# A change to a kernel

A Trainium2 kernel in raw Bass. Each change is traced through the code before it is run; then its result is given, and at the end why.

## The inputs

From the reference program:

~~~python
kernel_name = 'mk_flamingo_gated_d4_seqx_r8_41e615'
~~~

The reference program's inputs, by name, type and shape:

~~~text
x: float32 [4, 256, 256]
ctx_1024: float32 [4, 256, 128]
fside_BxSx2_0: float32 [4, 256, 2]
fside_BxS2xS2_0: float32 [4, 256, 256]
g_xattn: float32 [4]
g_ffn: float32 [4]
L0_xattn_in_proj_w: float32 [256, 128]
L0_xattn_conv_w: float32 [256, 4]
L0_xattn_conv_b: float32 [256]
L0_xattn_x_proj_w: float32 [40, 256]
L0_xattn_dt_proj_w: float32 [256, 8]
L0_xattn_dt_proj_b: float32 [256]
L0_xattn_A_log: float32 [256, 16]
L0_xattn_D: float32 [256]
L0_ffn_A: float32 [8, 64, 256]
L0_ffn_B: float32 [8, 256, 64]
L0_ffn_Wr: float32 [8, 256]
L0_ffn_br: float32 [8]
L1_xattn_Wq: float32 [256, 2048]
L1_xattn_Wk: float32 [128, 2048]
L1_xattn_Wv: float32 [128, 2048]
L1_xattn_Wo: float32 [2048, 256]
L1_xattn_gq: float32 [128]
L1_xattn_gk: float32 [128]
L1_ffn_w_gate: float32 [1024, 256]
L1_ffn_w_up: float32 [1024, 256]
L1_ffn_w_down: float32 [256, 1024]
L2_xattn_Wq: float32 [256, 256]
L2_xattn_Wkv: float32 [128, 512]
L2_xattn_Wout: float32 [256, 256]
L2_xattn_bout: float32 [256]
L2_ffn_gate_w: float32 [8, 256]
L2_ffn_w_up: float32 [8, 1024, 256]
L2_ffn_w_down: float32 [8, 256, 512]
L3_ffn_gate_w: float32 [256, 768]
L3_ffn_up_w: float32 [256, 768]
L3_ffn_down_w: float32 [768, 256]
L3_ffn_gate_scale: float32 [768]
L3_ffn_up_scale: float32 [768]
L3_ffn_down_scale: float32 [256]
~~~

## The kernel

This version passes the check below. Parts that the changes do not touch are left out, as marked.

~~~python
from contextlib import ExitStack
import numpy as np
import concourse.bass as bass
from concourse import mybir
ALU = mybir.AluOpType
ACT = mybir.ActivationFunctionType
AX = mybir.AxisListType
F32 = mybir.dt.float32
BF16 = mybir.dt.bfloat16
F16 = mybir.dt.float16
P = 128
NB, SEQ, DM = 4, 256, 256
NT = NB * SEQ // P
# ... lines 14 to 25 left out
def await_count(engine, semaphore, value):
    if isinstance(value, int) and value <= 0:
        return
    engine.wait_ge(semaphore, value)
# ... lines 30 to 33 left out
        self.X = sb("X", [P, NT, DM])
# ... lines 35 to 44 left out
        self.bank = ctx.enter_context(nc.psum_tensor("bank", [P, 8, HALF], F32))
# ... lines 46 to 79 left out
class Stage:
    def __init__(self, core, name):
        self.core, self.nc, self.name = core, core.nc, name
# ... lines 83 to 97 left out
    def sem(self, name):
        self.core.semaphores.append(self.nc.alloc_semaphore(name=f"{self.name}_{name}"))
        return self.core.semaphores[-1]
# ... lines 101 to 135 left out
    def norm_bring(self, act):
        c = self.core
        for h in range(2):
            act.wait_ge(self.turned, 4 * (h + 1))
            for k in range(DC):
                act.copy(c.xnT[:, k, h * HALF:(h + 1) * HALF], c.bank[:, 2 * k + h, :]).then_inc(self.xnT_ready, 1)
# ... lines 142 to 153 left out
def stage_ssm(core):
# ... lines 155 to 161 left out
    with core.stage("ssm") as s:
# ... lines 163 to 192 left out
        S = {n: s.sem(n) for n in names}
        b_in = [s.sem(f"b_in{r}") for r in range(NROW)]
        bank = core.bank
# ... lines 196 to 199 left out
        with nc.Block() as block:
# ... lines 201 to 304 left out
            def _(act):
# ... lines 306 to 317 left out
                act.copy(w_xT[:, :], bank[0:DR, 4, 0:CC * P]).then_inc(S["w_xT_ready"], 1)
                act.wait_ge(S["chained"], 1)
                act.copy(w_c[:, :, :], bank[:, 5, :].rearrange("p (k n) -> p k n", k=CC)).then_inc(S["w_c_ready"], 1)
                input_of(0)
                act.wait_ge(S["s_s"], 16)
                act.copy(select[:, :], select_in[:, :]).then_inc(S["select_ready"], 1)
# ... lines 324 to 345 left out
                act.copy(two(x_rows[:, :]), bank[0:2 * NS, 4:6, :]).then_inc(S["rows_ready"], 1)
# ... lines 347 to 495 left out
def stage_lora_moe(core):
# ... lines 497 to 500 left out
    with core.stage("lora") as s:
# ... lines 502 to 518 left out
        core.vo_in = s.sem("vo_in")
# ... lines 520 to 522 left out
        h_done, masked, h_turned, hT_ready, out_done, added = (s.sem(n) for n in (
            "h_done", "masked", "h_turned", "hT_ready", "out_done", "added"))
        bank = core.bank
        lgp = bank[:, 4, 0:2 * P].rearrange("p (h j r) -> p j h r", h=2, j=4)[:, :, :, 0:NE]
        gate = core.gates[:, 4:5]
        with nc.Block() as block:
# ... lines 529 to 548 left out
            def _(pe):
# ... lines 550 to 572 left out
                def out(t):
                    pe.wait_ge(hT_ready, t + 1)
                    if t >= 2:
                        pe.wait_ge(added, t - 1)
# ... lines 577 to 579 left out
                    last.then_inc(out_done, 1)
# ... lines 581 to 599 left out
            def _(act):
# ... lines 601 to 613 left out
                act.copy(l_rows[:, :], bank[:, 7, 0:SEQ]).then_inc(l_brought, 1)
                act.wait_ge(shifted, 1)
                act.activation(e8[:, :, :], lg[:, :, :], ACT.Exp).then_inc(exps, 1)
                for t in range(NT):
                    act.wait_ge(h_turned, t + 1)
                    if t >= 2:
                        act.wait_ge(out_done, t - 1)
                    act.copy(hmT[:, t % 2, :, :], bank[:, 2 + t % 2, :]).then_inc(hT_ready, 1)
# ... lines 622 to 649 left out
            def _(dve):
# ... lines 651 to 671 left out
                def add(t):
                    dve.wait_ge(out_done, t + 1)
                    dve.scalar_tensor_tensor(core.X[:, t, :], bank[:, 5 + t % 2, 0:DM], gate, core.X[:, t, :],
                                             ALU.mult, ALU.add).then_inc(added, 1)
# ... lines 676 to 720 left out
def stage_attention_16(core):
    nc, d = core.nc, core.dram
    NH, HD = 16, 128
# ... lines 724 to 727 left out
    with core.stage("a16") as s:
# ... lines 729 to 752 left out
        names = ("backs", "wq_hi", "wq_split", "xn_hi", "xn_split", "c_hi", "c_split", "wk_split", "vo_topped", "vo_sum", "vo_step", "vo_scaled", "vo_hi_ready", "vo_split",
                 "gain_done", "k_done", "k_squared", "k_brought", "k_sums", "k_logs", "k_rows", "k_spread", "key_ready", "vo_done", "vo_ready",
                 "added", "q_done", "q_squared", "q_ready", "q_sums", "q_logs", "q_rows", "q_turned", "q_factors", "s_done", "top", "bias_ready",
                 "exp_done", "inv_ready", "p_ready", "p_turned", "hi_ready", "pT_ready", "mix_done", "mix_hi_ready", "mix_ready", "out_done", "rounded", "tern_done")
        S = {n: s.sem(n) for n in names}
        bank = core.bank
# ... lines 759 to 770 left out
        with nc.Block() as block:
# ... lines 772 to 785 left out
            def _(pe):
# ... lines 787 to 910 left out
                def out(n, m, j):
# ... lines 912 to 915 left out
                    if first and n == NH:
                        pe.wait_ge(S["added"], j + 1)
# ... lines 918 to 923 left out
                    last.then_inc(S["out_done"], 1)
# ... lines 925 to 978 left out
            def _(act):
                def bring_vo(g):
                    act.wait_ge(S["vo_done"], g + 1)
                    act.copy(wvo[:, 2 * g:2 * g + 2, :], bank[:, VO_BANK[g % 4], :].rearrange("p (k n) -> p k n", k=2)
# ... lines 983 to 1061 left out
                def mix_high(n, j):
                    i = 2 * n + j
                    act.wait_ge(S["mix_done"], i + 1)
                    await_count(act, S["out_done"], 2 * n + (j - 1))
# ... lines 1066 to 1148 left out
            def _(dve):
# ... lines 1150 to 1256 left out
                def mix_low(n, j):
                    i = 2 * n + j
                    dve.wait_ge(S["mix_hi_ready"], i + 1)
                    await_count(dve, S["out_done"], 2 * n + (j - 1))
                    dve.scalar_tensor_tensor(mix_half[:, 1, j, :], bank[:, 5, 0:SEQ], 1.0 / P_SCALE, mix_half[:, 0, j, :],
                                             ALU.mult, ALU.subtract).then_inc(S["mix_ready"], 1)
                def add(m, j):
                    dve.wait_ge(S["vo_step"], 9)
                    dve.wait_ge(S["out_done"], 2 * NH * (m + 1) - 1 + j)
                    for q in range(2):
                        t = 4 * m + 2 * j + q
                        last = dve.scalar_tensor_tensor(core.X[:, t, :], bank[:, j, q * DM:(q + 1) * DM], out_back[:, 0:1],
                                                        core.X[:, t, :], ALU.mult, ALU.add)
                    last.then_inc(S["added"], 1)
                def first_unit():
                    top(0, 0)
                    factor(0, 0)
                    scale_top(0, 0, 0)
                    top(0, 1)
                    scale_top(0, 0, 1)
                    scale_keys(PAIRS - 1, 0)
                    invert(0, 0)
                    scale_keys(PAIRS - 1, 1)
                    vo_low(2)
                    invert(0, 1)
                    for j in range(2, 4):
                        scale_keys(PAIRS - 1, j)
                    bring(0, 0)
                    query_low(2, 0)
                def unit(n, p, later=True):
                    top(n, 0)
                    factor(n, p)
                    scale_top(n, p, 0)
                    mix_low(n - 1, 0)
                    bring(n - 1, 1)
                    if isinstance(n, int) and n == NH + 1:
                        add(0, 1)
                    invert(n, 0)
                    top(n, 1)
                    scale_top(n, p, 1)
                    mix_low(n - 1, 1)
                    if isinstance(n, int) and n == 1:
                        vo_low(3)
                    invert(n, 1)
                    bring(n, 0)
                    if later:
                        query_low(n + 2, p)
                first_unit()
                unit(1, 1)
                with dve.Fori(1, NH // 2) as i:
                    for p in range(2):
                        unit(2 * i + p, p)
                unit(NH, 0)
                add(0, 0)
                unit(NH + 1, 1)
                with dve.Fori(NH // 2 + 1, NH - 1) as i:
                    for p in range(2):
                        unit(2 * i + p, p)
                unit(2 * NH - 2, 0, later=False)
                unit(2 * NH - 1, 1, later=False)
                mix_low(2 * NH - 1, 0)
                bring(2 * NH - 1, 1)
                mix_low(2 * NH - 1, 1)
                for j in range(2):
                    add(1, j)
def stage_bitnet(core):
    nc, d = core.nc, core.dram
    FF = 1024
    FC = FF // P
    QMAX = 128.0
    EPS = 1e-5
    NW = DC * FF
    with core.stage("bit") as s:
        tern, wback = core.tern, core.wback
        w_gate, w_up = (tern[i][:, :].rearrange("p (c f) -> p c f", c=DC) for i in range(2))
        w_down = tern[2][:, :].rearrange("p (c f) -> p c f", c=FC)
        hadamard = s.sb("hadamard", [P, 3, P])
        amax, qscale, back, gback, uback = (s.sb(n, [P, NT]) for n in ("amax", "qscale", "back", "gback", "uback"))
        shifted = s.sb("shifted", [P, 2, DM])
        xq = s.sb("xq", [P, NT, DM], BF16)
        xqT = s.sb("xqT", [P, DC, NTOK], BF16)
        silu, up = s.sb("silu", [P, 2, HALF]), s.sb("up", [P, 2, HALF])
        inter = s.sb("inter", [P, 2, HALF])
        interT = s.sb("interT", [P, 2, HALF])
        fly = s.sb("fly", [P, 2, FF])
        fly2 = s.sb("fly2", [P, HALF])
        amax2, qscale2, back2 = (s.sb(n, [P, NT]) for n in ("amax2", "qscale2", "back2"))
        out_scale = s.sb("out_scale", [P, 1])
        fq = s.sb("fq", [P, 2, FF], BF16)
        fqT = s.sb("fqT", [P, 2, FC, P], BF16)
        consts, step = s.sem("consts"), s.sem("step")
        xq_scaled, xq_shifted = s.sem("xq_scaled"), s.sem("xq_shifted")
        xq_ready, xq_turned, xqT_ready = (s.sem(n) for n in ("xq_ready", "xq_turned", "xqT_ready"))
        gate_up, silu_done, inter_ready, inter_turned, interT_ready = (s.sem(n) for n in (
            "gate_up", "silu_done", "inter_ready", "inter_turned", "interT_ready"))
        negated = s.sem("negated")
# ... lines 1353 to 1358 stand in the diff
        XQ_BANK = (5, 7)
        with nc.Block() as block:
            @block.sync
            def _(sp):
                for k in range(2):
                    sp.dma_start(hadamard[:, k, :], d["hadamard"]).then_inc(consts, 16)
            @block.tensor
            def _(pe):
                def turn_xq(t):
                    pe.wait_ge(xq_ready, t + 1)
                    await_count(pe, xqT_ready, t - 1)
                    for c in range(DC):
                        last = pe.transpose(half_bf(XQ_BANK[t % 2])[:, c * P:(c + 1) * P], xq[:, t, c * P:(c + 1) * P],
                                            core.identh[:, :])
                    last.then_inc(xq_turned, 1)
                def gate_and_up(n):
                    t, h = n // 2, n % 2
                    pe.wait_ge(xqT_ready, t + 1)
                    await_count(pe, silu_done, n)
                    await_count(pe, up_done, n)
                    for k, w in enumerate((w_gate, w_up)):
                        for c in range(DC):
                            last = pe.matmul(bank[:, k, :], xqT[:, c, t * P:(t + 1) * P],
                                             w[:, c, h * HALF:(h + 1) * HALF], start=c == 0, stop=c == DC - 1)
                    last.then_inc(gate_up, 1)
                def turn(n):
                    pe.wait_ge(inter_ready, n + 1)
                    if n >= 1:
                        pe.wait_ge(interT_ready, n)
                    for j in range(4):
                        last = pe.transpose(bank[:, 2, j * P:(j + 1) * P], inter[:, n % 2, j * P:(j + 1) * P],
                                            core.ident[:, :])
                    last.then_inc(inter_turned, 1)
                def transform(n):
                    t, h = n // 2, n % 2
                    pe.wait_ge(interT_ready, n + 1)
                    await_count(pe, h_read if h else h_copied, t)
                    for j in range(4):
                        last = pe.matmul(bank[:, 3 + h, j // 2 * 2 * P:(j // 2 + 1) * 2 * P],
                                         interT[:, n % 2, j * P:(j + 1) * P],
                                         hadamard[:, j % 2:j % 2 + 2, :].rearrange("p k n -> p (k n)"),
                                         start=j % 2 == 0, stop=j % 2 == 1)
                    last.then_inc(h_done, 1)
                def turn_fq(t):
                    pe.wait_ge(fq_ready, t + 1)
# ... lines 1404 to 1417 stand in the diff
                turn_xq(1)
                gate_and_up(0)
                turn_xq(2)
                turn_xq(3)
                gate_and_up(1)
                pe.wait_ge(negated, 1)
                for n in range(2 * NT):
                    turn(n)
                    if n + 2 < 2 * NT:
                        gate_and_up(n + 2)
                    if n % 2 == 0 and n >= 6:
                        down(n // 2 - 3)
                    transform(n)
                    if n in (2, 3):
                        turn_xq(2 * n)
                        turn_xq(2 * n + 1)
                    if n % 2 == 1 and n >= 5:
                        turn_fq(n // 2 - 2)
                down(NT - 3)
                for t in (NT - 2, NT - 1):
                    turn_fq(t)
                    down(t)
            @block.scalar
            def _(act):
                s.norm_root(act)
                act.preload_act_table_set("silu_and_others")
                def bring_xq(t):
                    act.wait_ge(xq_turned, t + 1)
                    act.copy(xqT[:, :, t * P:(t + 1) * P], half_bf(XQ_BANK[t % 2])[:, 0:DC * P].rearrange("p (c n) -> p c n", c=DC)
                             ).then_inc(xqT_ready, 1)
                def silu_of(n):
                    act.wait_ge(gate_up, n + 1)
                    if n >= 2:
                        act.wait_ge(inter_ready, n - 1)
                    act.activation(silu[:, n % 2, :], bank[:, 0, :], ACT.Silu, scale=gback[:, n // 2:n // 2 + 1]
                                   ).then_inc(silu_done, 1)
                    act.activation(up[:, n % 2, :], bank[:, 1, :], ACT.Copy, scale=uback[:, n // 2:n // 2 + 1]
                                   ).then_inc(up_done, 1)
                def bring_half(t):
                    act.wait_ge(h_done, 2 * t + 1)
                    await_count(act, h_read, t)
                    act.copy(fly2[:, :], bank[:, 3, :]).then_inc(h_copied, 1)
                def bring(n):
                    act.wait_ge(inter_turned, n + 1)
                    if n >= 2:
                        act.wait_ge(h_done, n - 1)
                    act.copy(interT[:, n % 2, :], bank[:, 2, :]).then_inc(interT_ready, 1)
                def bring_fq(t):
                    act.wait_ge(fq_turned, t + 1)
                    if t >= 2:
                        act.wait_ge(out_done, t - 1)
                    act.copy(fqT[:, t % 2, :, :], half_bf(5)).then_inc(fqT_ready, 1)
                for t in range(2):
                    bring_xq(t)
                act.wait_ge(xq_scaled, 1)
                silu_of(0)
                for t in range(2, 4):
                    bring_xq(t)
                silu_of(1)
                act.wait_ge(xq_scaled, 2)
                for n in range(2 * NT):
                    if n % 2 == 1:
                        bring_half(n // 2)
                    bring(n)
                    if n + 2 < 2 * NT:
                        silu_of(n + 2)
                    if n in (2, 3):
                        bring_xq(2 * n)
                        bring_xq(2 * n + 1)
# ... lines 1487 to 1493 stand in the diff
                pool.tensor_scalar(hadamard[:, 2, :], hadamard[:, 1, :], -1.0, None, ALU.mult).then_inc(negated, 1)
                def inter_of(n):
                    pool.wait_ge(silu_done, n + 1)
                    pool.wait_ge(up_done, n + 1)
                    await_count(pool, inter_turned, n - 1)
                    pool.tensor_tensor(inter[:, n % 2, :], up[:, n % 2, :], silu[:, n % 2, :], ALU.mult).then_inc(inter_ready, 1)
                for n in range(2 * NT):
                    inter_of(n)
            @block.vector
            def _(dve):
                steps = [0]
                def chain(ins):
                    steps[0] += 1
                    ins.then_inc(step, 1)
                    dve.wait_ge(step, steps[0])
                halves = [range(h * NT // 2, (h + 1) * NT // 2) for h in range(2)]
                for tiles in halves:
                    for t in tiles:
                        dve.bn_stats(core.stats[:, t, :], core.X[:, t, :]).then_inc(s.stats_done, 1)
                    for t in tiles:
                        dve.wait_ge(s.stats_done, t + 1)
                        dve.bn_aggr(core.meanvar[:, t, :], core.stats[:, t, :]).then_inc(s.aggr_done, 1)
                def quantize(h, tiles):
                    cols = slice(tiles[0], tiles[-1] + 1)
                    dve.wait_ge(s.root_done, h + 1)
                    dve.reciprocal(core.rstd[:, cols], core.rstd[:, cols]).then_inc(s.rstd_done, 1)
                    dve.wait_ge(s.rstd_done, h + 1)
                    for t in tiles:
                        dve.tensor_scalar(core.xn[:, t, :], core.X[:, t, :], core.meanvar[:, t, 0:1], core.rstd[:, t:t + 1],
                                          ALU.subtract, ALU.mult).then_inc(s.xn_ready, 1)
                    dve.wait_ge(s.xn_ready, tiles[-1] + 1)
                    chain(dve.tensor_reduce(amax[:, cols], core.xn[:, cols, :], AX.X, ALU.max, apply_absolute_value=True))
                    chain(dve.tensor_scalar(amax[:, cols], amax[:, cols], EPS, None, ALU.max))
                    chain(dve.reciprocal(qscale[:, cols], amax[:, cols]))
                    chain(dve.tensor_scalar(qscale[:, cols], qscale[:, cols], QMAX, None, ALU.mult))
                    for t in tiles[0::2]:
                        for u in (t, t + 1):
                            dve.tensor_scalar(shifted[:, u % 2, :], core.xn[:, u, :], qscale[:, u:u + 1], ROUND,
                                              ALU.mult, ALU.add).then_inc(xq_shifted, 1)
                        if t == tiles[0]:
                            chain(dve.reciprocal(back[:, cols], qscale[:, cols]))
                        for u in (t, t + 1):
                            dve.wait_ge(xq_shifted, u + 1)
                            dve.tensor_scalar(xq[:, u, :], shifted[:, u % 2, :], ROUND, QMAX - 1, ALU.subtract, ALU.min
                                              ).then_inc(xq_ready, 1)
                        if t == tiles[0]:
                            chain(dve.tensor_scalar(gback[:, cols], back[:, cols], wback[:, 0:1], None, ALU.mult))
                            dve.tensor_scalar(uback[:, cols], back[:, cols], wback[:, 1:2], None, ALU.mult).then_inc(xq_scaled, 1)
                for h, tiles in enumerate(halves):
                    quantize(h, tiles)
                dve.wait_ge(xq_scaled, 2)
                chain(dve.tensor_scalar(out_scale[:, :], wback[:, 2:3], gate, 1.0 / 32, ALU.mult, ALU.mult))
                def butterflies(t):
                    dve.wait_ge(h_done, 2 * t + 2)
                    f0, f1 = fly[:, 0, :], fly[:, 1, :]
                    pair = lambda a, m: a.rearrange("p (a two b) -> p a two b", two=2, b=m * P)
                    dve.wait_ge(h_copied, t + 1)
                    chain(dve.tensor_tensor(fly[:, 0, 0:HALF], fly2[:, :], bank[:, 4, :], ALU.add))
                    dve.tensor_tensor(fly[:, 0, HALF:FF], fly2[:, :], bank[:, 4, :], ALU.subtract).then_inc(h_read, 1)
                    dve.wait_ge(h_read, t + 1)
                    pa, pb = pair(f0, 2), pair(f1, 2)
                    dve.tensor_tensor(pb[:, :, 0, :], pa[:, :, 0, :], pa[:, :, 1, :], ALU.add)
                    chain(dve.tensor_tensor(pb[:, :, 1, :], pa[:, :, 0, :], pa[:, :, 1, :], ALU.subtract))
                    col = slice(t, t + 1)
                    chain(dve.tensor_reduce(amax2[:, col], f1, AX.X, ALU.max, apply_absolute_value=True))
                    chain(dve.tensor_scalar(amax2[:, col], amax2[:, col], 1.0 / 128, EPS / 4, ALU.mult, ALU.max))
                    chain(dve.reciprocal(qscale2[:, col], amax2[:, col]))
                    chain(dve.tensor_scalar(f0, f1, qscale2[:, col], ROUND, ALU.mult, ALU.add))
                    if t >= 2:
                        dve.wait_ge(fq_turned, t - 1)
                    dve.tensor_scalar(fq[:, t % 2, :], f0, ROUND, QMAX - 1, ALU.subtract, ALU.min).then_inc(fq_ready, 1)
# ... lines 1565 to 1579 stand in the diff
    SCALE = float(HD) ** -0.5
    FREQS = (1.0, 0.01)
    PI = 3.1415925
    TURN_HI, TURN_LO = 6.28125, 2 * float(np.pi) - 6.28125
    EXPONENT = 0x7F800000
    TINY = 1e-30
    TOP = 2.0 ** 11
    XN_TOP = float(DM) ** 0.5
    SHIFT = 24
    SHIFT_ONE = 2.0 ** 13
    VW = HD + 1
    QUAD = 4
    ROWS = P // QUAD
    NQ = NH // QUAD
    NSTEP = NB * NQ
    AHEAD = 4
    NBLOCK = NSTEP // 2
    NSH = 4
    with core.stage("a32") as s:
        wq, wkv, wout = s.sb("wq", [P, DC, DM]), s.sb("wkv", [P, 2 * DM]), s.sb("wout", [P, DC, DM])
        later = core.wup[:, EARLY:, :].rearrange("p e n -> p (e n)")
        prob = later[:, 0:6 * 4 * SEQ].rearrange("p (f k n) -> p f k n", f=6, k=4)
        k_stack = later[:, 6 * 4 * SEQ:].bitcast(F16).rearrange("p (u n) -> p u n", u=NQ)
        later = core.wdn[:, EARLY:, :].rearrange("p e n -> p (e n)")
        q_stack = later[:, 0:NQ * NTOK // 2].bitcast(F16).rearrange("p (u n) -> p u n", u=NQ)
        ctxT = later[:, NQ * NTOK // 2:]
        bout = s.sb("bout", [P, DM])
        ident16 = s.sb("ident16", [P, P], F16)
        tall = s.sb("tall", [P, 4])
        bound, power, w_scale, exp_scale = s.sb("bound", [P, 2]), s.sb("power", [P, 2]), s.sb("w_scale", [P, 2]), s.sb("exp_scale", [P, 1])
        pos = s.sb("pos", [P, NT, 2])
        angle, turns, trig = (s.sb(n, [P, NT, 2, 4]) for n in ("angle", "turns", "trig"))
        cos8, sin8 = s.sb("cos8", [P, NT, 2, HD]), s.sb("sin8", [P, NT, 2, HD])
        straight, crossed = s.sb("straight", [P, 2, 2 * DM]), s.sb("crossed", [P, 2, 2 * DM])
        roped = s.sb("roped", [P, 2, 2 * DM])
        slots = s.sb("slots", [P, 2, 2, NH, ROWS], F16)
        values = s.sb("values", [P, NT, NH, VW])
        tops, shift = s.sb("tops", [P, 3, 2, 2 * QUAD]), s.sb("shift", [2 * QUAD, NSH, SEQ], F16)
        outT = s.sb("outT", [P, 2, SEQ])
        inverse, attn = s.sb("inverse", [P, 2, 2, QUAD]), s.sb("attn", [P, NT, DM])
        attnT = s.sb("attnT", [P, 2, DC, P])
        names = ("w_in", "pos_in", "step", "angles_ready", "trig_done", "tall_ready", "bounded", "ident16_ready",
                 "slots_clear", "values_one", "banks_clear", "qk_done", "values_done", "crossed_r", "roped_ready",
                 "hi_ready", "lo_ready", "v_ready", "turned32", "q_stacked", "k_stacked", "found", "top_done", "experts_in",
                 "top_turned", "shift_ready", "st_done", "exp_done", "av_done", "outT_ready", "quad_turned",
                 "inv_done", "attn_ready", "attn_turned", "attnT_ready", "out_done", "bias_added", "added")
        S = {n: s.sem(n) for n in names}
        placed = [s.sem(f"placed{k}") for k in range(NSH)]
        bank = core.bank
        half = lambda j: bank[:, j, :].bitcast(F16)
        gate = core.gates[:, 2:3]
        def turned_bank(n):
            return 6 if n == 0 else 7
        def find_banks(f, p):
            return 2 * ((2 * f + p + 1) % 3 if f < AHEAD else (4 * (f - AHEAD) + 2 * p + 1) % 3)
        def score_banks(f, p):
            return 2 * ((4 * f + 2 * p) % 3)
        with nc.Block() as block:
            @block.sync
            def _(sp):
                sp.dma_start(wkv[:, :], d["l2x_kv"]).then_inc(S["w_in"], 16)
                sp.dma_start(ctxT[:, :], d["ctxT"]).then_inc(S["w_in"], 16)
                sp.dma_start(pos[:, :, :], d["pos"].rearrange("(t p) k -> p t k", p=P)).then_inc(S["pos_in"], 16)
                for dst, n in ((wq, "l2x_q"), (wout, "l2x_out")):
                    sp.dma_start(dst[:, :, :], d[n].rearrange("(c p) n -> p c n", p=P)).then_inc(S["w_in"], 16)
                sp.dma_start(bout[:, :], d["l2x_bout"].partition_broadcast(P)).then_inc(S["w_in"], 16)
                for n in range(NBLOCK):
                    b, u = n // (NQ // 2), 2 * (n % (NQ // 2))
                    sp.wait_ge(S["shift_ready"], n + 1)
                    for k in range(2):
                        sp.dma_start(q_stack[SHIFT:P:ROWS, u + k, b * SEQ:(b + 1) * SEQ],
                                     shift[QUAD * k:QUAD * (k + 1), n % NSH, :]).then_inc(placed[n % NSH], 16)
                    if 2 <= n < 2 + EARLY:
                        load_expert(sp, core, n - 2).then_inc(S["experts_in"], 16)
                    elif 2 + EARLY <= n < 2 + 2 * EARLY:
                        load_expert_back(sp, core, n - 2 - EARLY).then_inc(S["experts_in"], 16)
                sp.wait_ge(S["experts_in"], 2 * EARLY * 16)
            @block.tensor
            def _(pe):
                s.norm_tensor(pe)
# ... lines 1660 to 1815 left out
                for t in range(NT):
# ... lines 1817 to 1819 left out
                    if t >= 2:
                        pe.wait_ge(S["added"], t - 1)
                    for c in range(DC):
                        last = pe.matmul(bank[:, 2 + t % 2, 0:DM], attnT[:, t % 2, c, :], wout[:, c, :], start=c == 0, stop=c == DC - 1)
                    last.then_inc(S["out_done"], 1)
            @block.scalar
            def _(act):
                s.norm_scalar(act)
                act.copy(ident16[:, :], core.ident[:, :]).then_inc(S["ident16_ready"], 1)
# ... lines 1829 to 1833 left out
                def bring_values(t):
                    act.wait_ge(S["values_done"], t + 1)
                    act.copy(values[:, t, :, 0:HD], bank[:, 3, 0:DM].rearrange("p (h d) -> p h d", d=HD)
                             ).then_inc(S["v_ready"], 1)
                def high(t):
# ... lines 1839 to 1841 left out
                    for k in range(2):
# ... lines 1843 to 1845 left out
                        last = act.copy(dst, src.unsqueeze(2).to_broadcast([P, NH, 2, HD]))
                    last.then_inc(S["hi_ready"], 1)
                def bring_q(t):
                    act.wait_ge(S["turned32"], t + 1)
                    act.copy(q_stack[:, :, t * P:(t + 1) * P], half(4 + 2 * (t % 2)).rearrange("p (u n) -> p u n", u=NQ)
# ... lines 1851 to 1867 left out
                def exps(f, p):
# ... lines 1869 to 1871 left out
                    at = score_banks(f, p)
                    act.activation(prob[:, 2 * (f % 3) + p, :, :], bank[:, at:at + 2, :].rearrange(
                        "p j (t n) -> p (j t) n", t=2), ACT.Exp, scale=exp_scale[:, 0:1]).then_inc(S["exp_done"], 1)
                def bring_quad(f):
# ... lines 1876 to 1878 left out
                    act.copy(outT[:, f % 2, :], bank[:, 6 + f % 2, 0:SEQ]).then_inc(S["outT_ready"], 1)
# ... lines 1880 to 1891 left out
                for t in range(NT):
                    act.wait_ge(S["attn_turned"], t + 1)
                    if t >= 2:
                        act.wait_ge(S["out_done"], t - 1)
                    act.copy(attnT[:, t % 2, :, :], bank[:, t % 2, 0:DM].rearrange("p (c n) -> p c n", c=DC)
                             ).then_inc(S["attnT_ready"], 1)
            @block.gpsimd
            def _(pool):
# ... lines 1900 to 1904 left out
                def low(t):
                    pool.wait_ge(S["hi_ready"], t + 1)
                    for k in range(2):
                        src = roped[:, t % 2, k * DM:(k + 1) * DM].rearrange("p (h d) -> p h d", d=HD)
                        at = 2 if k else 1
                        last = pool.tensor_tensor(slots[:, t % 2, k, :, at * HD:(at + 1) * HD], src, slots[:, t % 2, k, :, 0:HD],
# ... lines 1911 to 1929 left out
            def _(dve):
# ... lines 1931 to 1976 left out
                at = lambda a, e: a.rearrange("p (k h n two) -> p k h n two", k=2, two=2, n=HD // 2)[:, :, :, :, e]
                def rotate(t):
# ... lines 1979 to 1982 left out
                    for e in range(2):
                        last = dve.tensor_tensor(at(crossed[:, t % 2, :], e), at(bank[:, t % 3, :], 1 - e),
# ... lines 1985 to 1996 left out
                def top_pair(f, p):
# ... lines 1998 to 2001 left out
                    first, at = QUAD * (f % 2) + 2 * p, find_banks(f, p)
                    dve.tensor_reduce(tops[:, f // 2 % 3, :, first:first + 2].rearrange("p q h -> p h q"),
                                      bank[:, at:at + 2, :].rearrange("p h (q n) -> p h q n", q=2),
# ... lines 2005 to 2030 left out
                for t in range(NT):
                    dve.wait_ge(S["out_done"], t + 1)
                    dve.scalar_tensor_tensor(core.X[:, t, :], bank[:, 2 + t % 2, 0:DM], gate, core.X[:, t, :],
                                             ALU.mult, ALU.add).then_inc(S["added"], 1)
# ... lines 2035 to 2040 left out
def stage_moe(core):
    nc, d = core.nc, core.dram
    NE, FF = 8, 512
# ... lines 2044 to 2050 left out
    with core.stage("moe") as s:
# ... lines 2052 to 2058 left out
        before, ones_h = s.sb("before", [P, P], BF16), s.sb("ones_h", [P, P], BF16)
# ... lines 2060 to 2093 left out
        core.x_back = [s.sem(f"x_back{h}") for h in range(2)]
# ... lines 2095 to 2097 left out
        bank = core.bank
# ... lines 2099 to 2107 left out
        with nc.Block() as block:
# ... lines 2109 to 2230 left out
            def _(act):
# ... lines 2232 to 2237 left out
                act.copy(l_rows[:, :], bank[:, 7, 0:SEQ]).then_inc(l_brought, 1)
                act.wait_ge(shifted, 1)
                act.activation(e8[:, :, :], lg[:, :, :], ACT.Exp).then_inc(exps, 1)
                def bring_x(i):
# ... lines 2242 to 2244 left out
                    act.copy(xT[:, i % 2, :, :], bank[:, 5, 0:DM].rearrange("p (c n) -> p c n", c=DC)
# ... lines 2246 to 2251 left out
                def bring_a(i):
# ... lines 2253 to 2255 left out
                    act.copy(aT[:, i % 2, :, :], bank[:, 4, :].rearrange("p (c n) -> p c n", c=JC)).then_inc(aT_ready, 1)
# ... lines 2257 to 2441 left out
def stage_smooth_quant(core):
# ... lines 2443 to 2445 left out
    with core.stage("sq") as s:
# ... lines 2447 to 2469 left out
        both = lambda n: [s.sem(f"{n}{r}") for r in range(2)]
# ... lines 2471 to 2477 left out
        bank = core.bank
# ... lines 2479 to 2484 left out
        half_bf = lambda b: bank[:, b, :].bitcast(BF16)
        XB, WB = ((4, 5), (6,)), ((6, 7), (7,))
        with nc.Block() as block:
# ... lines 2488 to 2493 left out
            def _(pe):
# ... lines 2495 to 2500 left out
                def turn_ints(r, ints, dst, banks, h):
                    pe.wait_ge(ints[r], h + 1)
                    for c in range(CHUNKS[r]):
                        for t in range(NT // 2 * h, NT // 2 * (h + 1)):
                            last = pe.transpose(half_bf(banks[r][c])[:, t * P:(t + 1) * P],
# ... lines 2506 to 2518 left out
                def quantised(r):
                    C = CHUNKS[r]
# ... lines 2521 to 2544 left out
            def _(act):
# ... lines 2546 to 2555 left out
                def quantised(r):
# ... lines 2557 to 2563 left out
                    act.copy(xqT[r][:, :, :], half_bf_banks(XB[r])).then_inc(x_back[r], 1)
                    scale_row(r, 0)
                    act.wait_ge(w_turned[r], 1)
                    act.copy(wqT[r][:, 0, :], half_bf(WB[r][0])).then_inc(w_back[r], 1)
# ... lines 2568 to 2584 left out
            def _(dve):
# ... lines 2586 to 2603 left out
                def quantised(r):
                    C = CHUNKS[r]
# ... lines 2606 to 2610 left out
                    at = lambda k: slice((k % C) * NB + k // C, (k % C) * NB + k // C + 1)
                    for dst, values in ((diag_inv, inverse[r]), (diag, smooth[r])):
                        for h in range(C):
                            diagonals(dst, range(4 * h, 4 * h + 4), lambda k: values[:, at(k)]).then_inc(diag_s[r], 1)
# ... lines 2615 to 2627 left out
                    if C == 2:
                        dve.wait_ge(w_turned[r], 1)
                        dve.tensor_copy(wqT[r][:, 1, :], half_bf(WB[r][1])).then_inc(w_back[r], 1)
# ... lines 2631 to 2659 left out
def stage_fp8_ffn(core):
    nc, d = core.nc, core.dram
    FF = 768
    JC = FF // P
    with core.stage("fp8") as s:
# ... lines 2665 to 2672 left out
        gate_up, silu_done, fused, out_done, times, added = (s.sem(n) for n in (
            "gate_up", "silu_done", "fused", "out_done", "times", "added"))
        bank = core.bank
# ... lines 2676 to 2680 left out
        with nc.Block() as block:
            @block.tensor
            def _(pe):
# ... lines 2684 to 2697 left out
                for t in range(NT):
# ... lines 2699 to 2704 left out
                    if t % 2 == 1:
                        last.then_inc(out_done, 1)
            @block.scalar
            def _(act):
# ... lines 2709 to 2720 left out
                def high_part(n):
                    act.wait_ge(fused, n + 1)
                    act.copy(part_of(0, n), fuse[:, n % 2, :]).then_inc(f_hi, 1)
                silu_of(0)
                for n in range(2 * JC):
# ... lines 2726 to 2728 left out
                    if n >= 1:
                        act.wait_ge(f_rested, n)
                        act.copy(part_of(1, n - 1), f_rest[:, (n - 1) % 2, :]).then_inc(f_mid, 1)
                act.wait_ge(f_rested, 2 * JC)
                act.copy(part_of(1, 2 * JC - 1), f_rest[:, 1, :]).then_inc(f_mid, 1)
# ... lines 2734 to 2742 left out
            def _(dve):
# ... lines 2744 to 2764 left out
                for t in range(NT):
                    dve.wait_ge(out_done, t // 2 + 1)
                    if t >= 2:
                        dve.wait_ge(added, t - 1)
# ... lines 2769 to 2771 left out
                    dve.scalar_tensor_tensor(core.X[:, t, :], scaled[:, t % 2, :], gate, core.X[:, t, :],
                                             ALU.mult, ALU.add).then_inc(added, 1)
def build(nc, dram):
    with ExitStack() as ctx:
        core = Core(nc, ctx, dram)
# ... lines 2777 to 2839 left out
def _constants(np):
# ... lines 2841 to 2848 left out
    return {"row_of_ones": np.ones(32 * SEQ, bf16), "row_of_zeros": np.zeros(32 * SEQ, bf16),
            "ident": eye, "identh": eye.astype(bf16), "hadamard": h,
            "rank8": np.broadcast_to(np.arange(8, 0, -1, dtype=np.float32), (P, 8)).copy(),
# ... lines 2852 to 2868 left out
~~~

## The check

Each version is built for the chip and then run in the instruction-level simulator with its race detector on. The run must end, and the outputs must be finite and agree with the reference within bounds. A version can fail by a data race, a semaphore race, a deadlock, NaN or inf, wrong values, a read of memory that it has not written, or a refusal by the build. The simulator fills memory that was never written with NaN and refuses most reads of bytes that still belong to an earlier tile.

## Change 1, to the kernel above

~~~diff
--- before.py
+++ after.py
@@ -1353,6 +1353,7 @@
         up_done, h_copied = s.sem("up_done"), s.sem("h_copied")
         h_done, h_read, fq_ready, fq_turned, fqT_ready, out_done, added = (s.sem(n) for n in (
             "h_done", "h_read", "fq_ready", "fq_turned", "fqT_ready", "out_done", "added"))
+        last_half = s.sem("last_half")
         bank = core.bank
         gate = core.gates[:, 5:6]
         half_bf = lambda b: bank[:, b, :].bitcast(BF16)
@@ -1404,14 +1405,19 @@
                     if t >= 1:
                         pe.wait_ge(fqT_ready, t)
                     for j in range(FC):
-                        last = pe.transpose(half_bf(5)[:, j * P:(j + 1) * P], fq[:, t % 2, j * P:(j + 1) * P],
+                        b, at = (3, j - FC // 2) if t == NT - 1 and j >= FC // 2 else (5, j)
+                        last = pe.transpose(half_bf(b)[:, at * P:(at + 1) * P], fq[:, t % 2, j * P:(j + 1) * P],
                                             core.identh[:, :])
                     last.then_inc(fq_turned, 1)
                 def down(t):
                     pe.wait_ge(fqT_ready, t + 1)
-                    await_count(pe, added, t)
+                    await_count(pe, added, t - 1)
+                    if t == 1:
+                        pe.wait_ge(xqT_ready, NT)
+                    if t == NT - 1:
+                        pe.wait_ge(last_half, 1)
                     for j in range(FC):
-                        last = pe.matmul(bank[:, 6, 0:DM], fqT[:, t % 2, j, :], w_down[:, j, :],
+                        last = pe.matmul(bank[:, 6 + t % 2, 0:DM], fqT[:, t % 2, j, :], w_down[:, j, :],
                                          start=j == 0, stop=j == FC - 1)
                     last.then_inc(out_done, 1)
                 turn_xq(0)
@@ -1487,7 +1493,9 @@
                     if n % 2 == 1 and n >= 5:
                         bring_fq(n // 2 - 2)
                 bring_fq(NT - 2)
-                bring_fq(NT - 1)
+                act.wait_ge(fq_turned, NT)
+                act.wait_ge(out_done, NT - 2)
+                act.copy(fqT[:, 1, 0:FC // 2, :], half_bf(5)[:, 0:FC // 2 * P]).then_inc(fqT_ready, 1)
             @block.gpsimd
             def _(pool):
                 pool.wait_ge(consts, 2 * 16)
@@ -1565,15 +1573,18 @@
                     chain(dve.tensor_tensor(back2[:, col], amax2[:, col], out_scale[:, :], ALU.mult))
                 def add(t):
                     dve.wait_ge(out_done, t + 1)
-                    dve.scalar_tensor_tensor(core.X[:, t, :], bank[:, 6, 0:DM], back2[:, t:t + 1], core.X[:, t, :],
+                    dve.scalar_tensor_tensor(core.X[:, t, :], bank[:, 6 + t % 2, 0:DM], back2[:, t:t + 1], core.X[:, t, :],
                                              ALU.mult, ALU.add).then_inc(added, 1)
                 for t in range(NT):
                     if t >= 3:
                         add(t - 3)
                     await_count(dve, fq_ready, t)
                     butterflies(t)
-                for t in range(NT - 3, NT):
-                    add(t)
+                add(NT - 3)
+                add(NT - 2)
+                dve.wait_ge(fq_turned, NT)
+                dve.tensor_copy(fqT[:, 1, FC // 2:FC, :], half_bf(3)[:, 0:FC // 2 * P]).then_inc(last_half, 1)
+                add(NT - 1)
 def stage_attention_32(core):
     nc, d = core.nc, core.dram
     NH, HD = 32, 8
~~~

### Trace

**1. Hunks in order.**
- A new semaphore `last_half` is created in the bitnet stage.
- `turn_fq`: for t = NT-1 = 7, chunks j = 4..7 go to bank 3 at positions 0..3. All others stay in bank 5.
- `down`: the wait on `added` drops from t to t-1. At t = 1 there is a wait for `xqT_ready` 8, and at t = 7 a wait for `last_half` 1. The output bank is 6 + t % 2.
- ACT tail: `bring_fq(7)` becomes two waits and a copy of bank 5's first 512 bf16 into `fqT[:, 1, 0:4, :]`.
- DVE `add` reads bank 6 + t % 2. The tail is add(5), add(6), a wait, a copy of bank 3 into `fqT[:, 1, 4:8, :]` with `last_half`, then add(7).

**2. Constants.** SEQ = 256, NB = 4 and P = 128 give NT = 8. FF = 1024 gives FC = 8. DC = 2 and HALF = 512 follow from the shapes used (`bank` row of 512 fp32; DM = 256). `half_bf(b)` is 1024 bf16, so one full `fq` tile fills bank 5 and half a tile fills columns 0..511 of bank 3.

**3. Who else uses bank 7?** `XQ_BANK = (5, 7)`, so turn_xq(1), (3), (5), (7) write it and `bring_xq` on ACT reads it. PE issues turn_xq(6) and (7) at n = 3. down(0) is at n = 6 in bank 6, and down(1) is at n = 8 in bank 7. Could down(1) overwrite turned data that ACT is still copying? `pe.wait_ge(xqT_ready, NT)` asks for eight increments. ACT makes exactly eight, one per `bring_xq`, in tile order, the last at its n = 3. All reads of bank 7 have completed then. Does that wait block for ever? ACT's bring_xq(7) needs `xq_turned` 8, which PE gave at n = 3. It does not.

**4. Banks 6 and 7 alternating, with the looser wait.** down(t) waits for `added` ≥ t-1, meaning add(0) to add(t-2) have completed.
- down(0): value -1, and `await_count` returns. down(1): value 0, no wait; bank 7 was settled in step 3.
- down(2): `added` ≥ 1, so add(0) has read bank 6.
- down(5) at n = 16 does not exist in the loop; the last loop one is n = 14, down(4). Then `down(NT - 3)` is down(5), needing `added` 4, so add(3) has read bank 7.
- down(6): `added` 5, add(4) read bank 6. down(7): `added` 6, add(5) read bank 7.

In each case the previous user of the same bank is t-2, which is exactly what is awaited. While DVE reads one bank, PE writes the other; the Trainium skill's PSUM page makes collisions a matter of bank and quadrant, so two different banks do not collide. add(t) waits `out_done` t+1 and selects the same bank parity as down(t).

**5. Bank 3 for the last turn.** Bank 3 is written by transform(n) for even n (h = 0), last at n = 14, and read by `bring_half(t)`, last t = 7. Could turn_fq(7) write before ACT has copied transform(14)'s result? turn_fq(7) waits `fq_ready` 8. That increment comes from the last instruction of butterflies(7), which DVE started after `dve.wait_ge(h_copied, t + 1)` = 8, and ACT increments `h_copied` on completion of the copy of `bank[:, 3, :]`. The chain ACT read, DVE wait, `fq_ready`, PE closes it. transform(15) uses bank 4, so no later matmul enters bank 3. Bank 5's part of turn_fq(7) waits `fqT_ready` 7, which is bring_fq(6) finished.

Do bf16 transposes damage bits of an open group? The PSUM page says such a transpose clears its bank's bits. Bank 3 has no group left open and bank 7's groups are untouched. Each slice is 128 contiguous elements at an even start, so every pair is an aligned word.

**6. `fq_turned` as the signal for both banks.** Its increment sits on `last`, j = 7, in bank 3. PE matmuls complete in program order, as the TensorE page states, so reaching 8 also covers j = 0..3 in bank 5. ACT reads only bank 5 and DVE only bank 3, so their copies may overlap without sharing a bank.

**7. Overwriting `fqT` slot 1.** The previous reader is down(5). ACT waits `out_done` NT-2 = 6, the increment of down(5). The old bring_fq(7) had t-1 = 6, the same. The DVE copy has no such explicit wait; is it ordered after down(5)? DVE queued add(5) and add(6) before it, whose waits are `out_done` 6 and 7, both met earlier in the same queue. That orders the write after down(5). The two halves 0:4 and 4:8 do not overlap.

down(7) needs `fqT_ready` 8 (seven from bring_fq(0..6), one from the new copy) and `last_half` 1. Both halves are therefore complete. Chunk mapping: bank 3 position j-4 goes to chunk j, and `w_down[:, j, :]` matches.

**8. Deadlock at the tail.** PE order: down(5), turn_fq(6), down(6), turn_fq(7), down(7). DVE order: butterflies(7), add(5), add(6), copy, add(7).
- add(5) needs down(5), which needs `added` 4 (given by DVE at t = 6).
- down(6) needs `fqT_ready` 7 and `added` 5 (add(4) at DVE t = 7, before butterflies(7)).
- bring_fq(6) needs `out_done` 5 and `fq_turned` 7, both earlier.
- add(6) needs down(6). turn_fq(7) needs only `fq_ready` 8 and `fqT_ready` 7. The copy then has `fq_turned` 8, down(7) has `added` 6, and add(7) follows. No cycle.

**9. Middle trip.** DVE t = 4 does add(1), needing `out_done` 2 from down(1) at PE n = 8, issued before transform(8), which butterflies(4) needs anyway. down(1) needs bring_fq(1), after turn_fq(1) at n = 7, which needs `fq_ready` 2. No back edge from DVE t = 4.

**10. Operand legality.** DVE reading bf16 in PSUM at an aligned start and writing bf16 to SBUF is allowed. The output is [P, 4, 128] and the input [P, 512], equal in elements; ACT's copy already took [P, 8, 128] from [P, 1024], but whether `tensor_copy` also accepts unequal ranks is not shown by a printed line. That is the remaining doubt. The new semaphore adds one; the bitnet stage lists far fewer than the a16 stage, and the stage's release lines are left out.

**11. Semaphore races.** `last_half` has one increment and one wait. Each other count that the change touches still comes from a single engine in order. The stage ends with add(7), after down(7) consumed everything.

**12. Weighing.** No fault is found. The riskiest new access is DVE's write of `fqT[:, 1, 4:8, :]` from bank 3, closed by add(6)'s `dve.wait_ge(out_done, t + 1)` and `dve.wait_ge(fq_turned, NT)`. The forecast is a pass, with a small remainder for a builder shape check.

Verdict before the run: it passes the check (chance of passing: 88 in 100).

### Result

The version passed the check. It also gave the right result on a Trainium2 chip.

## Why change 1 passed

A near version failed with a data race:

~~~text
PsumBankConflict: PSUM bank conflict (core 0): Activation READ(bank) and the earlier DVE READ(bank) both use PSUM bank 5, partitions 0-31, and nothing orders them: the earlier instruction is DVE instruction #841 and engine Activation is only synchronized with DVE instructions through #837.
Prior Instruction I-4954 : DVE TensorCopy wait:S[bit_fq_turned]>=8 out=[dt.bfloat16@bit_fqT_set+1536:[[2048, 128], [1, 512]]] in=[dt.bfloat16@bank_set+5632:[[8192, 128], [1, 512]]]  update:S[bit_last_half]++1
[cut]
~~~

From that version to this one:

~~~diff
--- before.py
+++ after.py
@@ -1406,5 +1406,6 @@
                         pe.wait_ge(fqT_ready, t)
                     for j in range(FC):
-                        last = pe.transpose(half_bf(5)[:, j * P:(j + 1) * P], fq[:, t % 2, j * P:(j + 1) * P],
+                        b, at = (3, j - FC // 2) if t == NT - 1 and j >= FC // 2 else (5, j)
+                        last = pe.transpose(half_bf(b)[:, at * P:(at + 1) * P], fq[:, t % 2, j * P:(j + 1) * P],
                                             core.identh[:, :])
                     last.then_inc(fq_turned, 1)
@@ -1583,5 +1584,5 @@
                 add(NT - 2)
                 dve.wait_ge(fq_turned, NT)
-                dve.tensor_copy(fqT[:, 1, FC // 2:FC, :], half_bf(5)[:, FC // 2 * P:FC * P]).then_inc(last_half, 1)
+                dve.tensor_copy(fqT[:, 1, FC // 2:FC, :], half_bf(3)[:, 0:FC // 2 * P]).then_inc(last_half, 1)
                 add(NT - 1)
 def stage_attention_32(core):
~~~

The place most easily broken is the two-engine copy of the last tile. When `fq_turned` reaches 8, ACT's `act.copy(fqT[:, 1, 0:FC // 2, :], half_bf(5)[:, 0:FC // 2 * P])` and DVE's `tensor_copy` are both released, and nothing orders one after the other. The rule comes from the Trainium skill's PSUM page and from the message: two engines may not use one bank and quadrant at once, reads against reads and disjoint columns included.

The near version kept all eight chunks in bank 5. Its message names DVE's `TensorCopy`, `in=[dt.bfloat16@bank_set+5632`, which is bank 5 (5 × 1024 + 512), against Activation's read of bank 5, with Activation synchronized with DVE only through #837 while the copy is #841.

In this version `b, at = (3, j - FC // 2) if t == NT - 1 and j >= FC // 2 else (5, j)` puts the second half in bank 3 and DVE reads `half_bf(3)`. Bank 3 is free then: DVE's `dve.wait_ge(h_copied, t + 1)` in butterflies(7) puts ACT's last `bring_half` before `fq_ready` 8, which `turn_fq(7)` awaits, and transform(15) writes bank 4.

The trace in hindsight. The forecast was right. Steps 5 and 6 decided it: bank 3 is free by the time of `turn_fq(7)`, and ACT reads only bank 5 while DVE reads only bank 3.

One detail in step 5 is false: "the last instruction of butterflies(7)". The `chain(dve.tensor_tensor(back2[:, col], ...` follows the `fq_ready` instruction, so the increment is on the one before it; the order the step draws still holds.

The doubt in step 10 about unequal ranks in `tensor_copy` is settled by the pass. Step 10's comparison of semaphore numbers could not be completed from the printed code, since the release lines are left out, as the step says; the pass settles that too. Step 12 ranked the write of `fqT` as the riskiest access, while the near version broke at the bank the copies read.

To carry over. When the evacuation of one PSUM result is split between ACT and DVE on the same semaphore value, check that the halves lie in different banks (or quadrants), because disjoint columns of one bank still conflict, even between two reads; then check who last used the new bank.
